# A change to a kernel

A Trainium2 kernel in Tile. Each change is traced through the code before it is run; then its result is given, and at the end why.

## The inputs

The reference program's inputs, by name, type and shape:

~~~text
L0_attn_x: float32 [16, 512, 128]
L0_attn_qkv_w: float32 [128, 128]
L0_attn_temp: float32 [16, 1]
L0_attn_out_w: float32 [128, 128]
L0_attn_out_b: float32 [128]
L0_ffn_W1: float32 [4, 128, 512]
L0_ffn_b1: float32 [4, 512]
L0_ffn_W2: float32 [4, 512, 128]
L0_ffn_b2: float32 [4, 128]
L0_ffn_Wg: float32 [128, 4]
L0_ffn_bg: float32 [4]
L1_attn_w_qkv: float32 [128, 384]
L1_attn_w_proj: float32 [128, 128]
L1_attn_b_proj: float32 [128]
L1_ffn_expert_sel: float32 [32, 128]
L1_ffn_keys: float32 [32, 128, 64]
L1_ffn_values: float32 [32, 64, 128]
~~~

## The kernel

This version passes the check below.

~~~python
from contextlib import ExitStack
import concourse.bass as bass
import concourse.tile as tile
from concourse import mybir
from concourse._compat import with_exitstack
from concourse.masks import make_identity
F32 = mybir.dt.float32
F32R = mybir.dt.float32r
BF16 = mybir.dt.bfloat16
I32 = mybir.dt.int32
AF = mybir.ActivationFunctionType
ALU = mybir.AluOpType
AX = mybir.AxisListType
PSUM = bass.MemoryType.PSUM
DRAM = bass.MemoryType.DRAM
P = 128
NB = 16
T = 4
N = T * P
H = 16
HD = 8
E0, NC0 = 4, 4
E1, NC1 = 32, 16
UE = P // E1
TOPK = 4
LN_EPS = 1e-5
SCALE = HD**-0.5
HR = 3 * HD
KS = 4 * HR
KM = KS + 8
NKZ = 4
VS = 16
BLK = 256
BT = BLK // P
GROUPS = (((0, 4), (4, 10), (10, 16)), ((0, 4), (4, 10), (10, 16)))
XG = 9
GM = max(b - a for k in GROUPS for a, b in k)
MAXBLK = GM * N // BLK + E0 - 1
RING = 5
AHEAD = 1
GATES = 4
STATS = 6
FILL = 1
LEAD_IN = 11
LEAD = 24
BANKS_GELU = {"p1": 3, "p2": 2, "acc": 1, "mi": 2}
BANKS = {"p1": 3, "p2": 3, "acc": 1, "mi": 1}
SHARED = {"pr0": "hs", "pr1": "hh", "onl": "rb", "stage": "hh", "rope": "hl"}
@with_exitstack
def macaron(ctx: ExitStack, tc: tile.TileContext, a: dict, out: bass.AP):
    nc = tc.nc
    vec, act, gps, sync = nc.vector, nc.scalar, nc.gpsimd, nc.sync
    const = ctx.enter_context(tc.tile_pool(name="const", bufs=1))
    work = ctx.enter_context(tc.tile_pool(name="work", bufs=1))
    dram = ctx.enter_context(tc.tile_pool(name="dram", bufs=1, space=DRAM))
    pools = {"work": work, "const": const}
    banks = {}
    def share_psum(**bufs):
        if banks:
            pools["psum_stack"].close()
        stack = pools["psum_stack"] = ctx.enter_context(ExitStack())
        pools["ps"] = stack.enter_context(tc.tile_pool(name="ps", bufs=1, space=PSUM, reuse_waits="tile"))
        banks.update(bufs)
    share_psum(**BANKS_GELU)
    def psum(tag, shape=(P, N), dtype=F32):
        return pools["ps"].tile(list(shape), dtype, tag=tag, name=tag, bufs=banks[tag])
    def sb(tag, shape=(P, N), dtype=F32, bufs=1, pool="work"):
        return pools[pool].tile(list(shape), dtype, tag=SHARED.get(tag, tag), name=tag, bufs=bufs)
    def bc(ap, shape):
        return ap.to_broadcast(list(shape))
    def mm(out_, lhsT, rhs, start, stop):
        nc.tensor.matmul(out_, lhsT=lhsT, rhs=rhs, start=start, stop=stop)
    def mm3(out_, w, xs, start=True, stop=True):
        mm(out_, w[1], xs[0], start, False)
        mm(out_, w[0], xs[1], False, False)
        mm(out_, w[0], xs[0], False, stop)
    x = []
    def load_x(b):
        xb = const.tile([P, T, P], F32, tag=f"x{b}", name=f"x{b}")
        sync.dma_start(out=xb, in_=a["x"][b].rearrange("(p t) d -> p t d", t=T))
        x.append(xb)
    def held(name, shape, src, dtype=F32, pool="const"):
        t = sb(name, shape, dtype, pool=pool)
        sync.dma_start(out=t, in_=src)
        return t
    def split(name, cols, src, pool="const"):
        parts = [sb(name + p, (P, cols), F32R, pool=pool) for p in "hl"]
        for c in range(0, cols, N):
            w = min(N, cols - c)
            st = sb("stage", bufs=RING)[:, :w]
            sync.dma_start(out=st, in_=src[:, c : c + w])
            hi, lo = (p[:, c : c + w] for p in parts)
            act.copy(hi, st)
            vec.tensor_tensor(lo, st, hi, ALU.subtract)
        return parts
    def swap_pool(old, new, side):
        if old:
            stacks[old].close()
        stacks[new] = ctx.enter_context(ExitStack())
        pools[new] = stacks[new].enter_context(
            tc.tile_pool(name=new, bufs=1, side=side, reuse_waits="tile")
        )
    stacks = {}
    swap_pool(None, "lanes", "left")
    swap_pool(None, "early", "right")
    for b in range(*GROUPS[0][0]):
        load_x(b)
    ident = const.tile([P, P], F32, tag="ident", name="ident")
    make_identity(nc, ident)
    identb = const.tile([P, P], BF16, tag="identb", name="identb")
    vec.tensor_copy(identb, ident)
    identr = const.tile([P, P], F32R, tag="identr", name="identr")
    vec.tensor_copy(identr, ident)
    mhalf = const.tile([P, T], F32, tag="mhalf", name="mhalf")
    gps.memset(mhalf, -0.5)
    wg = held("wg", (P, E0), a["wg"])
    bg = held("bg", (P, E0), a["bg"])
    rank = held("rank", (P, E0), a["rank"])
    below = held("below", (P, P), a["below"], BF16)
    ones = held("ones", (P, P), a["ones"], BF16)
    onesf = held("onesf", (P, T * NB), a["onesf"])
    starts = held("starts", (P, MAXBLK), a["starts"])
    b1 = held("b1", (P, NC0, E0), a["b1"])
    b2 = held("b2", (P, E0), a["b2"])
    b2h = const.tile([P, E0], F32, tag="b2h", name="b2h")
    vec.tensor_scalar(b2h, b2, 0.5, None, ALU.mult)
    zero = sb("yrow", (P, BLK), bufs=2, pool="early")
    vec.memset(zero, 0.0)
    nblk = lambda k, g: (GROUPS[k][g][1] - GROUPS[k][g][0]) * N // BLK + E0 - 1
    rows_in, rows_out = [], []
    for g in range(max(len(k) for k in GROUPS)):
        n = max(nblk(k, g) for k in range(2) if g < len(GROUPS[k]))
        rows_in.append(dram.tile([n * BLK, P], F32, tag=f"rin{g}", name=f"rin{g}"))
        rows_out.append(dram.tile([n * BLK, P], F32, tag=f"rout{g}", name=f"rout{g}"))
    def clear(g, lo, hi):
        sync.dma_start(
            out=rows_in[g][lo * BLK : hi * BLK, :].rearrange("(p r) d -> p r d", p=P),
            in_=bc(zero.rearrange("p (r d) -> p r d", d=P)[:, :1, :], (P, (hi - lo) * BLK // P, P)),
        )
    w1s = dram.tile([E0, P, 2, NC0 * P], F32, tag="w1s", name="w1s")
    def stash(e):
        st = sb("stage", bufs=RING)
        sync.dma_start(out=st, in_=a["w1"][e])
        hi = sb("hs", dtype=F32R, bufs=RING)
        act.copy(hi, st)
        lo = sb("hl", dtype=F32R, bufs=RING)
        vec.tensor_tensor(lo, st, hi, ALU.subtract)
        yield
        for i, part in enumerate((hi, lo)):
            sync.dma_start(out=w1s[e, :, i, :], in_=part.bitcast(F32))
    def normed(bs, who, where, eng=None):
        most, *small = {"s": (STATS, F32, 2, "lanes"), "g": (GATES, F32, 2, "early")}.get(who, (1, F32, 2))
        n = len(bs)
        st = sb(who + "st", (P, most, T, 6), *small)
        mv = sb(who + "mv", (P, most, T, 2), *small)
        for i, b in enumerate(bs):
            for t in range(T):
                vec.bn_stats(st[:, i, t, :], x[b][:, t, :])
                vec.bn_aggr(mv[:, i, t, :], st[:, i, t, :])
        rs = sb(who + "rs", (P, most, T), *small)
        vec.tensor_scalar(rs[:, :n, :], mv[:, :n, :, 1], LN_EPS, None, ALU.add)
        gps.tensor_tensor(rs[:, :n, :], rs[:, :n, :], bc(mhalf[:, None, :], (P, n, T)), ALU.pow)
        yield
        xns = []
        for i, b in enumerate(bs):
            tag, bufs, pool = where(i)
            xn = sb(tag, (P, T, P), bufs=bufs, pool=pool)
            for t in range(T):
                (eng or vec).tensor_scalar(
                    xn[:, t, :], x[b][:, t, :], mv[:, i, t, 0:1], rs[:, i, t : t + 1], ALU.subtract, ALU.mult
                )
            xns.append(xn)
        return xns
    def turned(xn, ring="mi"):
        tp = psum(ring, xn.shape)
        for t in range(xn.shape[1]):
            nc.tensor.transpose(tp[:, t, :], xn[:, t, :], ident)
        return tp.rearrange("p t d -> p (t d)")
    def halves(tp, tags, bufs=1, pool="work"):
        xh = sb(tags[0], tp.shape, F32R, bufs, pool)
        act.copy(xh, tp)
        xl = sb(tags[1], tp.shape, F32R, bufs, pool)
        vec.tensor_tensor(xl, tp, xh, ALU.subtract)
        return xh, xl
    def add_back(b, yt, ring="mi"):
        tp = psum(ring, (P, T, P))
        for t in range(T):
            nc.tensor.transpose(tp[:, t, :], yt[:, t * P : (t + 1) * P], ident)
        vec.tensor_tensor(x[b], tp, x[b], ALU.add)
    def abreast(gens):
        gens = list(gens)
        while gens:
            gens = [g for g in gens if next(g, StopIteration) is not StopIteration]
            yield
    def staggered(gens):
        gens, live = list(gens), []
        while gens or live:
            live += gens[:1]
            del gens[:1]
            live = [g for g in live if next(g, StopIteration) is not StopIteration]
            yield
    groups = {}
    rows = {}
    def gates(k, g, bs):
        lo, hi = GROUPS[k][g]
        if bs[0] == lo:
            groups[k, g] = {"oh": sb("oh", (P, T * GM, E0), BF16, bufs=4, pool="early")}
        oh = groups[k, g]["oh"]
        xns = yield from normed(bs, "g", lambda i: ("xg", XG, "early"))
        yield
        yield from abreast(gate(k, b, xn, oh[:, (b - lo) * T : (b - lo + 1) * T, :]) for b, xn in zip(bs, xns))
    def gate(k, b, xn, oh):
        rows[k, b] = xn
        xf = sb("xf", bufs=GATES, pool="early")
        act.copy(xf, turned(xn))
        yield
        lp = psum("mi", (P, T, E0))
        for t in range(T):
            mm(lp[:, t, :], xf[:, t * P : (t + 1) * P], wg, True, True)
        lg = sb("lg0", (P, T, E0), bufs=GATES, pool="early")
        vec.tensor_tensor(lg, lp, bc(bg[:, None, :], (P, T, E0)), ALU.add)
        yield
        mx = sb("mx0", (P, T), bufs=GATES, pool="early")
        vec.tensor_reduce(mx, lg, AX.X, ALU.max)
        eq = sb("eq0", (P, T, E0), bufs=GATES, pool="early")
        vec.tensor_tensor(eq, lg, bc(mx[:, :, None], (P, T, E0)), ALU.is_equal)
        rk = sb("rk0", (P, T, E0), bufs=GATES, pool="early")
        vec.tensor_tensor(rk, eq, bc(rank[:, None, :], (P, T, E0)), ALU.mult)
        mr = sb("mr0", (P, T), bufs=GATES, pool="early")
        vec.tensor_reduce(mr, rk, AX.X, ALU.max)
        vec.tensor_tensor(oh, rk, bc(mr[:, :, None], (P, T, E0)), ALU.is_equal)
    def place(k, g):
        lo, hi = GROUPS[k][g]
        n = (hi - lo) * T
        nb = nblk(k, g)
        oh = groups[k, g]["oh"][:, :n, :]
        flat = oh.rearrange("p n e -> p (n e)")
        cp = psum("mi", (P, 2, n, E0))
        mm(cp[:, 0, :, :].rearrange("p n e -> p (n e)"), ones, flat, True, True)
        mm(cp[:, 1, :, :].rearrange("p n e -> p (n e)"), below, flat, True, True)
        cnt = sb("cnt", (P, T * GM, E0), pool="early")[:, :n, :]
        vec.tensor_copy(cnt, cp[:, 0, :, :])
        off = sb("off", (P, T * GM, E0), pool="early")[:, :n, :]
        vec.tensor_tensor(off, cp[:, 1, :, :], cnt, ALU.subtract)
        cum = sb("cum", (P, E0, T * GM), pool="early")[:, :, :n]
        for e in range(E0):
            vec.tensor_tensor_scan(cum[:, e, :], onesf[:, :n], cnt[:, :, e], 0.0, ALU.mult, ALU.add)
        vec.tensor_tensor(off, off, cum.rearrange("p e n -> p n e"), ALU.add)
        al = sb("al", (P, E0), I32, pool="early")
        vec.tensor_scalar(al, cum[:, :, n - 1], float(BLK - 1), None, ALU.add)
        sh = BLK.bit_length() - 1
        vec.tensor_scalar(al, al, sh, sh, ALU.logical_shift_right, ALU.logical_shift_left)
        alf = sb("alf", (P, E0), pool="early")
        vec.tensor_copy(alf, al)
        st = sb("st", (P, E0), pool="early")
        vec.tensor_tensor_scan(st, onesf[:, :E0], alf, 0.0, ALU.mult, ALU.add)
        vec.tensor_tensor(st, st, alf, ALU.subtract)
        vec.tensor_tensor(off, off, bc(st[:, None, :], (P, n, E0)), ALU.add)
        vec.tensor_tensor(off, off, oh, ALU.mult)
        posf = sb("posf", (P, T * GM), pool="early")[:, :n]
        vec.tensor_reduce(posf, off, AX.X, ALU.add)
        pos = sb("pos", (P, T * GM), I32, bufs=4, pool="early")
        groups[k, g]["placed"] = vec.tensor_copy(pos[:, :n], posf)
        groups[k, g]["pos"] = pos
        ge = sb("ge", (P, MAXBLK, E0), pool="early")[:, :nb, :]
        vec.tensor_tensor(
            ge, bc(starts[:, :nb, None], (P, nb, E0)), bc(st[:, None, :], (P, nb, E0)), ALU.is_ge
        )
        ids = sb("ids", (P, MAXBLK), bufs=2, pool="early")
        vec.tensor_reduce(ids[:, :nb], ge, AX.X, ALU.add)
        idi = sb("idi", (P, MAXBLK), I32, bufs=4, pool="early")
        vec.tensor_scalar(idi[:, :nb], ids[:, :nb], -1.0, None, ALU.add)
        groups[k, g]["ids"] = idi
        vec.tensor_tensor(ge[:, :, : E0 - 1], ge[:, :, : E0 - 1], ge[:, :, 1:], ALU.subtract)
        bp = sb("bp", (P, MAXBLK, NC0 + 1, E0), pool="early")[:, :nb, :, :]
        for c in range(NC0):
            vec.tensor_tensor(bp[:, :, c, :], ge, bc(b1[:, None, c, :], (P, nb, E0)), ALU.mult)
        vec.tensor_tensor(bp[:, :, NC0, :], ge, bc(b2h[:, None, :], (P, nb, E0)), ALU.mult)
        bias = sb("bias", (P, MAXBLK, NC0 + 1), bufs=4, pool="early")
        vec.tensor_reduce(bias[:, :nb, :], bp, AX.X, ALU.add)
        groups[k, g]["bias"] = bias
    def scatter(k, g):
        lo, hi = GROUPS[k][g]
        pos = groups[k, g]["pos"]
        key = f"scatter{k}{g}"
        for b in range(lo, hi):
            for t in range(T):
                i = (b - lo) * T + t
                ins = gps.indirect_dma_start(
                    out=rows_in[g][:, :],
                    out_offset=bass.IndirectOffsetOnAxis(ap=pos[:, i : i + 1], axis=0),
                    in_=rows[k, b][:, t, :],
                    in_offset=None,
                ).ins
                if i:
                    tc.declare_no_dep(ins, group=key, reason="no two tokens have the same position")
                tc.add_to_no_dep_group(key, ins)
                yield
    def load_block(k, g, j):
        e = nc.values_load(
            groups[k, g]["ids"][0:1, j : j + 1],
            engines=[mybir.EngineType.SP],
            min_val=0,
            max_val=E0 - 1,
            skip_runtime_bounds_check_because="it counts which of the E0 experts start by then, less one",
        )
        xb = sb("xb", (P, BT, P), bufs=AHEAD + 1, pool="early")
        groups[k, g]["load"] = sync.dma_start(
            out=xb, in_=rows_in[g][j * BLK : (j + 1) * BLK, :].rearrange("(p t) d -> p t d", t=BT)
        )
        w1 = sb("bw1", (P, 2, NC0 * P), F32R, bufs=AHEAD + 1, pool="early")
        sync.dma_start(out=w1.bitcast(F32), in_=w1s[bass.ds(e, 1)].rearrange("o p k n -> p (o k) n"))
        w2 = sb("bw2", (P, NC0 * P), bufs=AHEAD + 1, pool="early")
        sync.dma_start(out=w2, in_=a["w2"][bass.ds(e, 1)].rearrange("o p n -> p (o n)"))
        return halves(turned(xb, "p2"), ("bxh", "bxl"), AHEAD + 1, "early"), (w1[:, 0, :], w1[:, 1, :]), w2
    def block(k, g, j, xs, w1, w2):
        bias = groups[k, g]["bias"]
        acc = psum("acc", (P, BLK))
        for c in range(NC0):
            hp = psum("p1", (P, BLK))
            mm3(hp, [m[:, c * P : (c + 1) * P] for m in w1], xs)
            hs = sb("hs", (P, BLK), bufs=RING)
            act.activation(hs, hp, AF.Gelu, bias=bias[:, j, c : c + 1])
            mm(acc, w2[:, c * P : (c + 1) * P], hs, c == 0, c == NC0 - 1)
        yt = sb("ysT", (P, BT, P), bufs=2, pool="early")
        act.activation(
            yt.rearrange("p t d -> p (t d)"), acc, AF.Identity, bias=bias[:, j, NC0 : NC0 + 1], scale=0.5
        )
        yr = sb("yrow", (P, BT, P), bufs=2, pool="early")
        vec.tensor_copy(yr, turned(yt, "p2").rearrange("p (t d) -> p t d", t=BT))
        sync.dma_start(out=rows_out[g][j * BLK : (j + 1) * BLK, :].rearrange("(p t) d -> p t d", t=BT), in_=yr)
    def blocks(k, g, due=()):
        n = nblk(k, g)
        due = list(due)
        for j in range(n + AHEAD):
            if len(due) <= j < n:
                due.append(load_block(k, g, j))
            if j >= AHEAD:
                block(k, g, j - AHEAD, *due.pop(0))
    def gather(k, g, b):
        pos = groups[k, g]["pos"]
        for t in range(T):
            i = (b - GROUPS[k][g][0]) * T + t
            gps.indirect_dma_start(
                out=x[b][:, t, :],
                out_offset=None,
                in_=rows_out[g][: nblk(k, g) * BLK, :],
                in_offset=bass.IndirectOffsetOnAxis(ap=pos[:, i : i + 1], axis=0),
                compute_op=ALU.add,
            )
    def stats(bs):
        xns = yield from normed(bs, "s", lambda i: lane_ring(i, 0))
        yield
        yield from abreast(stat(*c) for c in zip(bs, xns, range(STATS)))
    def lane_ring(lane, i):
        if lane < 2:
            return f"s{i}", 2, "work"
        if lane < 4:
            return ("hh", "hl")[lane - 2], RING, "work"
        return f"f{lane}{i}", 1, "lanes"
    def stat(b, xn, lane):
        def buf(tag, shape=(P, N), dtype=F32):
            if tag in ("s0", "s1", "s2", "s3", "s4"):
                ring, bufs, pool = lane_ring(lane, int(tag[1]))
                return sb(ring, shape, dtype, bufs, pool)
            return sb(tag, shape, dtype, STATS, "lanes")
        tp = turned(xn)
        xh = buf("s1", dtype=F32R)
        act.copy(xh, tp)
        xl = buf("s2", dtype=F32R)
        vec.tensor_tensor(xl, tp, xh, ALU.subtract)
        xs = (xh, xl)
        yield
        wp = psum("mi")
        mm3(wp, wtok, xs)
        wsq = buf("s4")
        ss = buf("ss", (P, 1))
        act.activation(wsq, wp, AF.Square, accum_out=ss)
        w = buf("s3")
        vec.tensor_copy(w, wp)
        yield
        rn = buf("rn", (P, 1))
        vec.tensor_scalar(rn, ss, 1e-24, None, ALU.max)
        vec.reciprocal(rn, rn)
        hn = buf("hn", (P, H))
        vec.tensor_scalar(hn, headt, rn, None, ALU.mult)
        yield
        sp = psum("mi", (P, T, H))
        for t in range(T):
            mm(sp[:, t, :], wsq[:, t * P : (t + 1) * P], hn, True, True)
        mx = buf("mxs", (P, T))
        vec.tensor_reduce(mx, sp, AX.X, ALU.max)
        ex = buf("exs", (P, T, H))
        vec.tensor_tensor(ex, sp, bc(mx[:, :, None], (P, T, H)), ALU.subtract)
        act.activation(ex, ex, AF.Exp)
        yield
        den = buf("dens", (P, T))
        vec.tensor_reduce(den, ex, AX.X, ALU.add)
        rden = buf("rdens", (P, T))
        vec.reciprocal(rden, den)
        pi = buf("pi", (P, T, H))
        vec.tensor_tensor(pi, ex, bc(rden[:, :, None], (P, T, H)), ALU.mult)
        pix = buf("s0", (P, T * H, HD))
        vec.tensor_copy(pix, bc(pi.rearrange("p t h -> p (t h)")[:, :, None], (P, T * H, HD)))
        yield
        tp = turned(pix.rearrange("p (t h) d -> p t (h d)", t=T))
        pit = buf("s2")
        spi = buf("spi", (P, 1))
        act.activation(pit, tp, AF.Copy, accum_out=spi)
        prod = buf("s1")
        dr = buf("dr", (P, 1))
        vec.scalar_tensor_tensor(prod, pit, 1.0, wsq, ALU.mult, ALU.mult, accum_out=dr)
        rp = buf("rp", (P, 1))
        vec.tensor_scalar(rp, spi, 1e-8, None, ALU.add)
        vec.reciprocal(rp, rp)
        at = buf("at", (P, 1))
        vec.tensor_scalar(at, dr, rp, 1.0, ALU.mult, ALU.add)
        vec.reciprocal(at, at)
        ot = buf("s4")
        vec.scalar_tensor_tensor(ot, w, at, pit, ALU.mult, ALU.mult)
        yield
        yp = psum("mi")
        mm(yp, wout, ot, True, True)
        yt = buf("s1")
        act.activation(yt, yp, AF.Identity, bias=bout, scale=-1.0)
        yield
        add_back(b, yt)
    relu_in = {}
    def relu_prep(b):
        (xn,) = yield from normed((b,), "r", lambda i: ("s0", 2, "work"))
        yield
        tp = turned(xn)
        xs = halves(tp, ("s1", "s2"), 2)
        xf = sb("s4", bufs=2)
        act.copy(xf, tp)
        yield
        lp = psum("mi", (P, T, E1))
        for t in range(T):
            mm(lp[:, t, :], xf[:, t * P : (t + 1) * P], wsel, True, True)
        g = sb("g", (P, T, E1 + TOPK))
        vec.memset(g[:, :, E1:], -1.0)
        act.activation(g[:, :, :E1], lp, AF.Sigmoid)
        yield
        top = sb("top", (P, T, 8))
        rest = sb("rest", (P, T, E1 + TOPK))
        for t in range(T):
            vec.max(top[:, t, :], g[:, t, :E1])
        vec.memset(top[:, :, TOPK:], -1.0)
        yield
        for t in range(T):
            vec.match_replace(rest[:, t, :], top[:, t, :], g[:, t, :], 0.0)
        yield
        gf = sb("gf", (P, T, E1))
        vec.tensor_tensor(gf, g[:, :, :E1], rest[:, :, :E1], ALU.subtract)
        gs = sb("gs", (P, T, 3, E1), BF16)
        vec.tensor_copy(gs[:, :, 0, :], gf)
        vec.tensor_tensor(gf, gf, gs[:, :, 0, :], ALU.subtract)
        vec.tensor_copy(gs[:, :, 1, :], gf)
        vec.tensor_tensor(gs[:, :, 2, :], gf, gs[:, :, 1, :], ALU.subtract)
        yield
        tp = psum("mi", (3 * E1, N), BF16)
        for t in range(T):
            nc.tensor.transpose(tp[:, t * P : (t + 1) * P], gs[:, t, :, :].rearrange("p k e -> p (k e)"), identb)
        gt = sb("gt", (3 * E1, N), BF16)
        act.copy(gt, tp)
        yield
        gp = psum("mi")
        mm(gp, sel1, gt, True, True)
        gate_ = sb("s3", bufs=2)
        act.copy(gate_, gp)
        relu_in[b] = (xs, gate_)
    def relu(b, hurried):
        xs, gate_ = relu_in.pop(b)
        acc = psum("acc")
        for c in range(NC1):
            hp = psum("p1")
            mm3(hp, [w[:, c * P : (c + 1) * P] for w in keys], xs)
            hg = sb("hs", bufs=RING)
            vec.scalar_tensor_tensor(hg, hp, 0.0, gate_, ALU.max, ALU.mult)
            hh = sb("hh", dtype=F32R, bufs=RING)
            act.copy(hh, hg)
            hl = sb("hl", dtype=F32R, bufs=RING)
            (vec if hurried or c % 4 == 3 else gps).tensor_tensor(hl, hg, hh, ALU.subtract)
            mm3(acc, [w[:, c * P : (c + 1) * P] for w in vals], (hh, hl), c == 0, c == NC1 - 1)
            yield
        yt = sb("yt", bufs=2)
        act.activation(yt, acc, AF.Copy, scale=0.5)
        add_back(b, yt, "p2")
    def store(b):
        sync.dma_start(out=out[b].rearrange("(p t) d -> p t d", t=T), in_=x[b])
    pads = {}
    def make_pads():
        swap_pool("early", "late", "right")
        late = pools["late"]
        pat = late.tile([P, 4], F32, tag="pat", name="pat")
        sync.dma_start(out=pat, in_=a["pat"])
        for i in range(2):
            t = late.tile([P, T, H + 1, VS], F32, tag=f"v{i}", name=f"v{i}")
            gps.memset(t, 0.0)
            gps.memset(t[:, :, :, HD : HD + 1], 1.0)
            pads[f"v{i}"] = t
            yield
        for i in range(NKZ):
            for j in range(4):
                t = late.tile([KM, N], F32R, tag=f"kz{i}{j}", name=f"kz{i}{j}")
                gps.memset(t[:KS, :].bitcast(F32), 0.0)
                vec.tensor_copy(t[KS:KM, :], bc(pat[KS:KM, j : j + 1], (KM - KS, N)))
                pads[f"kz{i}{j}"] = t
                yield
    ready = {}
    def attn_prep(b):
        (xn,) = yield from normed((b,), "a", lambda i: ("s0", 2, "work"), eng=gps)
        yield
        xs = halves(turned(xn), ("s4", "s0"), 2)
        yield
        d = ready[b] = {}
        for n in ("q", "k"):
            t12 = []
            for part, tab in ((n, wts["cos"]), (n + "s", wts["sin"])):
                pp = psum("mi")
                mm3(pp, wts[part], xs)
                t = sb("rope", bufs=RING)
                vec.tensor_tensor(t, pp, tab, ALU.mult)
                t12.append(t)
                yield
            f = t12[0]
            gps.tensor_tensor(f, f, t12[1], ALU.add)
            h = sb("qkh", dtype=F32R, bufs=2, pool="late")
            act.copy(h, f)
            lo = sb("qkl", dtype=F32R, pool="late")
            gps.tensor_tensor(lo, f, h, ALU.subtract)
            dt = dram.tile([H, HR, N], F32, tag=f"{n}d", name=f"{n}d", bufs=2)
            for i, s in enumerate((h, h, lo) if n == "q" else (h, lo, h)):
                gps.dma_start(out=dt[:, i * HD : (i + 1) * HD, :], in_=s.bitcast(F32))
            d[n] = dt
            yield
        vp = pads[f"v{b % 2}"]
        wv = wts["v"]
        vps = psum("mi", (P, T, P))
        for t in range(T):
            tok = slice(t * P, (t + 1) * P)
            mm(vps[:, t, :], xs[1][:, tok], wv[0], True, False)
            mm(vps[:, t, :], xs[0][:, tok], wv[1], False, False)
            mm(vps[:, t, :], xs[0][:, tok], wv[0], False, True)
        for t in range(T):
            act.copy(vp[:, t, :H, :HD], vps[:, t, :].rearrange("p (h d) -> p h d", d=HD))
    units = {}
    def load_unit(u):
        b, g = divmod(u, 4)
        d = ready[b]
        qt = sb("qt", (KM, N), F32R, bufs=NKZ, pool="late")
        sync.dma_start(out=qt[:KS, :].bitcast(F32), in_=d["q"][4 * g : 4 * g + 4].rearrange("h r n -> (h r) n"))
        kz = []
        for j in range(4):
            t = pads[f"kz{u % NKZ}{j}"]
            sync.dma_start(out=t[HR * j : HR * (j + 1), :].bitcast(F32), in_=d["k"][4 * g + j])
            kz.append(t)
        units[u] = qt, kz
    def maxima(u):
        qt, kz = units[u]
        mneg = sb("mneg", (P, T, 4), bufs=3, pool="late")
        for t in range(T):
            for j in range(4):
                sp = psum("p1")
                mm(sp, qt[:KS, t * P : (t + 1) * P], kz[j][:KS, :], True, True)
                vec.tensor_reduce(mneg[:, t, j : j + 1], sp, AX.X, ALU.max, negate=True)
                if t < T - 1 or j < 3:
                    yield
        mh = sb("mh", (P, T, 4, 2), F32R, bufs=3, pool="late")
        vec.tensor_copy(mh[:, :, :, 0], mneg)
        vec.tensor_tensor(mh[:, :, :, 1], mneg, mh[:, :, :, 0], ALU.subtract)
        tp = psum("mi", (8, N), F32R)
        for t in range(T):
            nc.tensor.transpose(tp[:, t * P : (t + 1) * P], mh[:, t, :, :].rearrange("p j k -> p (j k)"), identr)
        act.copy(qt[KS:KM, :], tp)
        yield
    behind = []
    accs = {}
    def score(u, kt, j):
        qt, kz = units[u]
        sp = psum("p2")
        mm(sp, kz[j][:KM, kt * P : (kt + 1) * P], qt[:KM, :], True, True)
        pr = sb(f"pr{kt % 2}", bufs=RING)
        act.activation(pr, sp, AF.Exp, scale=SCALE)
        behind.append((u, kt, j, pr))
    def products(od):
        four = behind[:4]
        del behind[:4]
        u, kt = four[0][:2]
        b, g = divmod(u, 4)
        if kt == 0:
            accs[u] = psum("acc")
        acc = accs[u]
        with tc.manual_schedule(engines={mybir.EngineType.PE}):
            for *_, j, pr in reversed(four):
                vh = pads[f"v{b % 2}"][:, kt, 4 * g + j : 4 * g + j + 2, :].rearrange("p h d -> p (h d)")
                mm(acc[32 * j : 32 * j + 32, :], vh, pr, kt == 0, kt == T - 1)
        if kt == T - 1:
            os = sb("os", bufs=2, pool="late")
            act.copy(os, accs.pop(u))
            act.dma_start(out=od[b][g], in_=os)
    def attn_end(b, od):
        rows_ = od.rearrange("g (j r) n -> (g j) r n", r=32)
        ov = sb("ov", pool="late")
        gps.dma_start(out=ov, in_=rows_[:, :HD, :])
        den = sb("den", (P, N // HD), pool="late")
        gps.dma_start(out=den, in_=rows_[:, HD, :].rearrange("h (c w) -> h c w", c=HD))
        vec.reciprocal(den, den)
        rd = dram.tile([H, N], F32, tag="rd", name="rd", bufs=2)
        gps.dma_start(out=rd.rearrange("h (c w) -> h c w", c=HD), in_=den)
        rb = sb("rb", pool="late")
        gps.dma_start(out=rb, in_=bc(rd[:, None, :], (H, HD, N)))
        gps.tensor_tensor(ov, ov, rb, ALU.mult)
        oh = sb("onh", dtype=F32R, pool="late")
        act.copy(oh, ov)
        ol = sb("onl", dtype=F32R, pool="late")
        gps.tensor_tensor(ol, ov, oh, ALU.subtract)
        yield
        yp = psum("mi")
        mm3(yp, wts["proj"], (oh, ol))
        yt = sb("yt", bufs=2)
        act.activation(yt, yp, AF.Identity, bias=wts["bproj"])
        yield
        add_back(b, yt)
    def run(gen):
        for _ in gen:
            pass
    def abreast_of(group, most):
        lo, hi = group
        n = -(-(hi - lo) // most)
        cuts = [lo + (hi - lo) * i // n for i in range(n + 1)]
        return [range(p, q) for p, q in zip(cuts, cuts[1:])]
    def relus(hurried=0, after=None, beside=(), from_=0):
        beside = iter(beside)
        run(relu_prep(0))
        yield
        for b in range(NB):
            prep = relu_prep(b + 1) if b + 1 < NB else iter(())
            for _ in relu(b, b < hurried):
                next(prep, None)
                if b >= from_:
                    next(beside, None)
            run(prep)
            if after:
                after(b)
            yield
        run(beside)
    nk = [len(k) for k in GROUPS]
    run(abreast(gates(0, 0, (b,)) for b in range(*GROUPS[0][0])))
    place(0, 0)
    clear(0, 0, rows_in[0].shape[0] // BLK)
    run(scatter(0, 0))
    hold = ExitStack()
    hold.enter_context(tc.issue_after(groups[0, 0]["placed"].ins))
    stashed = [stash(e) for e in range(E0)]
    for gen in stashed:
        next(gen)
    for b in range(GROUPS[0][0][1], NB):
        load_x(b)
    run(abreast(stashed))
    due = [load_block(0, 0, 0)]
    with tc.issue_after(groups[0, 0]["load"].ins):
        for g in range(1, len(rows_in)):
            clear(g, 0, rows_in[g].shape[0] // BLK)
    wtok = split("wtok", P, a["wtok"])
    temp = held("temp", (P, H), a["temp"])
    heads = held("heads", (P, H), a["heads"])
    headt = const.tile([P, H], F32, tag="headt", name="headt")
    vec.tensor_tensor(headt, heads, temp, ALU.mult)
    wout = held("wout", (P, P), a["wout"])
    bout = held("bout", (P, 1), a["bout"])
    wsel = held("wsel", (P, E1), a["wsel"])
    sel1 = held("sel1", (3 * E1, P), a["sel1"], BF16)
    def gathered(k, g):
        for b in range(*GROUPS[k][g]):
            gather(k, g, b)
    carry = []
    for g in range(1, nk[0]):
        for bs in abreast_of(GROUPS[0][g], GATES):
            run(abreast([gates(0, g, bs)] + carry))
            carry = []
        place(0, g)
        carry = [scatter(0, g)]
    hold.close()
    for g in range(nk[0]):
        if g == nk[0] - 1:
            run(abreast(carry))
            carry = []
        blocks(0, g, due)
        due = ()
        last = None
        for bs in abreast_of(GROUPS[0][g], STATS):
            for b in bs:
                gather(0, g, b)
            run(abreast([stats(bs)] + carry + ([gates(1, g, last)] if last else [])))
            carry, last = [], bs
        for bs in abreast_of((last[0], last[-1] + 1), GATES):
            run(gates(1, g, bs))
        place(1, g)
        carry = [scatter(1, g)]
    run(abreast(carry))
    swap_pool("lanes", "weights", "left")
    keys = split("keys", NC1 * P, a["keys"], pool="weights")
    vals = split("vals", NC1 * P, a["vals"], pool="weights")
    nu, ns = 4 * NB, 64 * NB
    agenda = {}
    wts = {}
    ods = {}
    maxs = (s for u in range(nu) for s in maxima(u))
    taken = 0
    loaded = 0
    def spread(gen, steps):
        for s in steps:
            agenda.setdefault(s, []).append(gen)
    def load_to(n):
        nonlocal loaded
        while loaded < min(n, nu):
            load_unit(loaded)
            loaded += 1
    def take(n):
        nonlocal taken
        while taken < min(n, ns):
            next(maxs, None)
            taken += 1
    def lead_in():
        yield from make_pads()
        for n in ("q", "qs", "k", "ks", "v", "proj"):
            wts[n] = split("w" + n, P, a["w" + n], pool="late")
            yield
        for n, shape in (("bproj", (P, 1)), ("cos", (P, N)), ("sin", (P, N))):
            wts[n] = held(n, shape, a[n], pool="late")
        for b in range(1, NB):
            spread(attn_prep(b), [64 * b - 100 + 4 * i for i in range(9)] + [64 * b - 48])
        for _ in attn_prep(0):
            yield
            yield
        for s in sorted(k for k in agenda if k < 0):
            for gen in agenda[s]:
                next(gen, None)
            yield
        load_to(NKZ - 1)
        yield
        for n in range(0, LEAD, 2):
            take(n + 2)
            yield
    first = relus(FILL, beside=lead_in(), from_=LEAD_IN)
    for g in range(nk[1]):
        if g == nk[1] - 1:
            next(first)
        blocks(1, g)
        if g == nk[1] - 1:
            share_psum(**BANKS)
            for _ in range(FILL):
                next(first)
        gathered(1, g)
    run(first)
    for s in range(ns):
        u, n = divmod(s, 16)
        if s % 64 == 0:
            ods[s // 64] = dram.tile([4, P, N], F32, tag="od", name="od", bufs=2)
        score(u, *divmod(n, 4))
        for gen in agenda.get(s, ()):
            next(gen, None)
        if n == 2:
            load_to(u + NKZ)
        take(s + 1 + LEAD)
        if len(behind) > 7:
            products(ods)
            if (s - 7) % 64 == 60:
                spread(attn_end((s - 7) // 64, ods[(s - 7) // 64]), (s + 1, s + 25, s + 28))
        if s == ns - 48:
            second = relus(after=store)
            next(second)
    while behind:
        products(ods)
    end = attn_end(NB - 1, ods[NB - 1])
    next(end)
    for s in sorted(k for k in agenda if k >= ns):
        for gen in agenda[s]:
            next(gen, None)
    next(second)
    run(end)
    run(second)
def _constants():
    import ml_dtypes
    import numpy as np
    f = np.float32
    inv = f(1.0) / f(10000.0) ** (np.arange(0, HD, 2, dtype=f) / f(HD)) * f(3.0)
    ang = np.arange(N, dtype=f)[:, None] * inv[None, :]
    tabs = []
    for v, sign in ((np.cos(ang), 1.0), (np.sin(ang), -1.0)):
        v = v.astype(f).reshape(P, T, HD // 2, 1) * np.array([sign, 1.0], f)
        v = v.reshape(P, T, HD).transpose(2, 1, 0).reshape(HD, N)
        tabs.append(np.tile(v, (H, 1)))
    sel1 = np.zeros((3, E1, P), f)
    for e in range(E1):
        sel1[:, e, e * UE : (e + 1) * UE] = 1.0
    heads = np.zeros((P, H), f)
    heads[np.arange(P), np.arange(P) // HD] = 1.0
    pat = np.zeros((P, 4), f)
    for j in range(4):
        pat[KS + 2 * j : KS + 2 * j + 2, j] = 1.0
    return {
        "cos": tabs[0],
        "sin": tabs[1],
        "below": np.triu(np.ones((P, P), f), 1).astype(ml_dtypes.bfloat16),
        "ones": np.ones((P, P), ml_dtypes.bfloat16),
        "onesf": np.ones((P, T * NB), f),
        "starts": np.tile(np.arange(MAXBLK, dtype=f) * BLK, (P, 1)),
        "sel1": sel1.reshape(3 * E1, P).astype(ml_dtypes.bfloat16),
        "heads": heads,
        "pat": pat,
        "rank": np.tile(np.arange(E0, 0, -1, dtype=f), (P, 1)),
    }
def kernel(**inputs):
    import numpy as np
    import concourse.bacc as bacc
    from concourse.bass_utils import run_bass_kernel_spmd
    v = {k: np.asarray(t) for k, t in inputs.items()}
    wqkv = v["L1_attn_w_qkv"].reshape(P, 3, P)
    swapped = wqkv.reshape(P, 3, P // 2, 2)[:, :, :, ::-1].reshape(P, 3, P)
    laid = {
        "x": v["L0_attn_x"],
        "wtok": v["L0_attn_qkv_w"].T,
        "temp": np.broadcast_to(v["L0_attn_temp"].reshape(1, H), (P, H)),
        "wout": v["L0_attn_out_w"].T,
        "bout": v["L0_attn_out_b"].reshape(P, 1),
        "w1": v["L0_ffn_W1"],
        "b1": v["L0_ffn_b1"].reshape(E0, NC0, P).transpose(2, 1, 0),
        "w2": v["L0_ffn_W2"].reshape(E0, NC0, P, P).transpose(0, 2, 1, 3).reshape(E0, P, NC0 * P),
        "b2": v["L0_ffn_b2"].T,
        "wg": v["L0_ffn_Wg"],
        "bg": np.broadcast_to(v["L0_ffn_bg"].reshape(1, E0), (P, E0)),
        "wq": wqkv[:, 0],
        "wqs": swapped[:, 0],
        "wk": wqkv[:, 1],
        "wks": swapped[:, 1],
        "wv": wqkv[:, 2],
        "wproj": v["L1_attn_w_proj"],
        "bproj": v["L1_attn_b_proj"].reshape(P, 1),
        "wsel": v["L1_ffn_expert_sel"].T,
        "keys": v["L1_ffn_keys"].reshape(E1, P, NC1, UE).transpose(1, 2, 0, 3).reshape(P, NC1 * P),
        "vals": v["L1_ffn_values"].reshape(E1, NC1, UE, P).transpose(0, 2, 1, 3).reshape(P, NC1 * P),
        **_constants(),
    }
    nc = bacc.Bacc("TRN2", target_bir_lowering=False, num_devices=1)
    arrays, aps = {}, {}
    for name, t in laid.items():
        t = np.ascontiguousarray(t)
        arrays[f"in_{name}"] = t
        aps[name] = nc.dram_tensor(f"in_{name}", t.shape, mybir.dt.from_np(t.dtype), kind="ExternalInput").ap()
    out = nc.dram_tensor("out", (NB, N, P), F32, kind="ExternalOutput").ap()
    with tile.TileContext(nc, schedule_with_timeline_sim=True) as tc:
        macaron(tc, aps, out)
    r = run_bass_kernel_spmd(nc, [arrays], core_ids=[0])
    return r.results[0]["out"]
~~~

## The check

Each version is built for the chip and then run in the instruction-level simulator with its race detector on. The run must end, and the outputs must be finite and agree with the reference within bounds. A version can fail by a data race, a semaphore race, a deadlock, NaN or inf, wrong values, a read of memory that it has not written, or a refusal by the build. The simulator fills memory that was never written with NaN and refuses most reads of bytes that still belong to an earlier tile. Tile gives a tile its slot at its first write; tiles of one tag take their slots in the order in which the code first writes them, while other ready work may be reordered; a deadlock over slots is found when the kernel is built.

## Change 1, to the kernel above

~~~diff
--- before.py
+++ after.py
@@ -37,7 +37,9 @@
 GM = max(b - a for k in GROUPS for a, b in k)
 MAXBLK = GM * N // BLK + E0 - 1
 RING = 5
-AHEAD = 1
+AHEAD = 2
+CLEAR = 3
+PAIR = 2
 GATES = 4
 STATS = 6
 FILL = 1
@@ -137,21 +139,16 @@
             out=rows_in[g][lo * BLK : hi * BLK, :].rearrange("(p r) d -> p r d", p=P),
             in_=bc(zero.rearrange("p (r d) -> p r d", d=P)[:, :1, :], (P, (hi - lo) * BLK // P, P)),
         )
-    w1s = dram.tile([E0, P, 2, NC0 * P], F32, tag="w1s", name="w1s")
+    w1s = sb("w1s", (P, E0, 2, NC0 * P), F32R, pool="early")
     def stash(e):
         st = sb("stage", bufs=RING)
         sync.dma_start(out=st, in_=a["w1"][e])
-        hi = sb("hs", dtype=F32R, bufs=RING)
-        act.copy(hi, st)
-        lo = sb("hl", dtype=F32R, bufs=RING)
-        vec.tensor_tensor(lo, st, hi, ALU.subtract)
-        yield
-        for i, part in enumerate((hi, lo)):
-            sync.dma_start(out=w1s[e, :, i, :], in_=part.bitcast(F32))
+        act.copy(w1s[:, e, 0, :], st)
+        vec.tensor_tensor(w1s[:, e, 1, :], st, w1s[:, e, 0, :], ALU.subtract)
     def normed(bs, who, where, eng=None):
-        most, *small = {"s": (STATS, F32, 2, "lanes"), "g": (GATES, F32, 2, "early")}.get(who, (1, F32, 2))
+        most, *small = {"s": (PAIR, F32, 4, "lanes"), "g": (GATES, F32, 3, "early")}.get(who, (1, F32, 2))
         n = len(bs)
-        st = sb(who + "st", (P, most, T, 6), *small)
+        st = sb(who + "st", (P, most, T, 6), F32, 1, *small[2:])
         mv = sb(who + "mv", (P, most, T, 2), *small)
         for i, b in enumerate(bs):
             for t in range(T):
@@ -208,8 +205,8 @@
         oh = groups[k, g]["oh"]
         xns = yield from normed(bs, "g", lambda i: ("xg", XG, "early"))
         yield
-        yield from abreast(gate(k, b, xn, oh[:, (b - lo) * T : (b - lo + 1) * T, :]) for b, xn in zip(bs, xns))
-    def gate(k, b, xn, oh):
+        yield from abreast(gate(k, g, b, xn, oh[:, (b - lo) * T : (b - lo + 1) * T, :]) for b, xn in zip(bs, xns))
+    def gate(k, g, b, xn, oh):
         rows[k, b] = xn
         xf = sb("xf", bufs=GATES, pool="early")
         act.copy(xf, turned(xn))
@@ -228,7 +225,8 @@
         vec.tensor_tensor(rk, eq, bc(rank[:, None, :], (P, T, E0)), ALU.mult)
         mr = sb("mr0", (P, T), bufs=GATES, pool="early")
         vec.tensor_reduce(mr, rk, AX.X, ALU.max)
-        vec.tensor_tensor(oh, rk, bc(mr[:, :, None], (P, T, E0)), ALU.is_equal)
+        ins = vec.tensor_tensor(oh, rk, bc(mr[:, :, None], (P, T, E0)), ALU.is_equal)
+        groups[k, g].setdefault("chosen", []).append(ins)
     def place(k, g):
         lo, hi = GROUPS[k][g]
         n = (hi - lo) * T
@@ -309,7 +307,9 @@
             out=xb, in_=rows_in[g][j * BLK : (j + 1) * BLK, :].rearrange("(p t) d -> p t d", t=BT)
         )
         w1 = sb("bw1", (P, 2, NC0 * P), F32R, bufs=AHEAD + 1, pool="early")
-        sync.dma_start(out=w1.bitcast(F32), in_=w1s[bass.ds(e, 1)].rearrange("o p k n -> p (o k) n"))
+        sync.dma_start(
+            out=w1.bitcast(F32), in_=w1s.bitcast(F32)[:, bass.ds(e, 1), :, :].rearrange("p o k n -> p (o k) n")
+        )
         w2 = sb("bw2", (P, NC0 * P), bufs=AHEAD + 1, pool="early")
         sync.dma_start(out=w2, in_=a["w2"][bass.ds(e, 1)].rearrange("o p n -> p (o n)"))
         return halves(turned(xb, "p2"), ("bxh", "bxl"), AHEAD + 1, "early"), (w1[:, 0, :], w1[:, 1, :]), w2
@@ -329,14 +329,18 @@
         yr = sb("yrow", (P, BT, P), bufs=2, pool="early")
         vec.tensor_copy(yr, turned(yt, "p2").rearrange("p (t d) -> p t d", t=BT))
         sync.dma_start(out=rows_out[g][j * BLK : (j + 1) * BLK, :].rearrange("(p t) d -> p t d", t=BT), in_=yr)
-    def blocks(k, g, due=()):
+    def blocks(k, g, beside=()):
         n = nblk(k, g)
-        due = list(due)
+        due = []
+        beside = iter(beside)
         for j in range(n + AHEAD):
-            if len(due) <= j < n:
+            if j < n:
                 due.append(load_block(k, g, j))
+                with tc.issue_after(groups[k, g]["load"].ins):
+                    next(beside, None)
             if j >= AHEAD:
                 block(k, g, j - AHEAD, *due.pop(0))
+        run(beside)
     def gather(k, g, b):
         pos = groups[k, g]["pos"]
         for t in range(T):
@@ -348,10 +352,11 @@
                 in_offset=bass.IndirectOffsetOnAxis(ap=pos[:, i : i + 1], axis=0),
                 compute_op=ALU.add,
             )
-    def stats(bs):
-        xns = yield from normed(bs, "s", lambda i: lane_ring(i, 0))
-        yield
-        yield from abreast(stat(*c) for c in zip(bs, xns, range(STATS)))
+    def stats(g, bs, first):
+        xns = yield from normed(bs, "s", lambda i: lane_ring(first + i, 0))
+        yield
+        yield from abreast(stat(*c) for c in zip(bs, xns, range(first, STATS)))
+        yield from gates(1, g, bs)
     def lane_ring(lane, i):
         if lane < 2:
             return f"s{i}", 2, "work"
@@ -648,20 +653,20 @@
     nk = [len(k) for k in GROUPS]
     run(abreast(gates(0, 0, (b,)) for b in range(*GROUPS[0][0])))
     place(0, 0)
-    clear(0, 0, rows_in[0].shape[0] // BLK)
-    run(scatter(0, 0))
-    hold = ExitStack()
-    hold.enter_context(tc.issue_after(groups[0, 0]["placed"].ins))
-    stashed = [stash(e) for e in range(E0)]
-    for gen in stashed:
-        next(gen)
     for b in range(GROUPS[0][0][1], NB):
         load_x(b)
-    run(abreast(stashed))
-    due = [load_block(0, 0, 0)]
-    with tc.issue_after(groups[0, 0]["load"].ins):
-        for g in range(1, len(rows_in)):
-            clear(g, 0, rows_in[g].shape[0] // BLK)
+    clear(0, 0, rows_in[0].shape[0] // BLK)
+    ahead = [gates(0, 1, bs) for bs in abreast_of(GROUPS[0][1], GATES)]
+    for i, gen in enumerate(ahead):
+        with tc.issue_after(groups[0, 0]["chosen"][1].ins if i == 0 else groups[0, 0]["placed"].ins):
+            next(gen)
+    run(scatter(0, 0))
+    with tc.issue_after(groups[0, 0]["placed"].ins):
+        for e in range(E0):
+            stash(e)
+        for gen in ahead:
+            run(gen)
+    place(0, 1)
     wtok = split("wtok", P, a["wtok"])
     temp = held("temp", (P, H), a["temp"])
     heads = held("heads", (P, H), a["heads"])
@@ -674,28 +679,24 @@
     def gathered(k, g):
         for b in range(*GROUPS[k][g]):
             gather(k, g, b)
-    carry = []
-    for g in range(1, nk[0]):
-        for bs in abreast_of(GROUPS[0][g], GATES):
-            run(abreast([gates(0, g, bs)] + carry))
-            carry = []
-        place(0, g)
-        carry = [scatter(0, g)]
-    hold.close()
+    blocks(0, 0, beside=(clear(g, j, min(j + CLEAR, n)) for g in (1, 2) for n in (rows_in[g].shape[0] // BLK,) for j in range(0, n, CLEAR)))
+    run(scatter(0, 1))
+    for bs in abreast_of(GROUPS[0][2], GATES):
+        run(gates(0, 2, bs))
+    place(0, 2)
+    carry = [scatter(0, 2)]
     for g in range(nk[0]):
         if g == nk[0] - 1:
             run(abreast(carry))
             carry = []
-        blocks(0, g, due)
-        due = ()
-        last = None
+        if g:
+            blocks(0, g)
         for bs in abreast_of(GROUPS[0][g], STATS):
             for b in bs:
                 gather(0, g, b)
-            run(abreast([stats(bs)] + carry + ([gates(1, g, last)] if last else [])))
-            carry, last = [], bs
-        for bs in abreast_of((last[0], last[-1] + 1), GATES):
-            run(gates(1, g, bs))
+            run(abreast(carry))
+            carry = []
+            run(abreast(stats(g, bs[i : i + PAIR], i) for i in range(0, len(bs), PAIR)))
         place(1, g)
         carry = [scatter(1, g)]
     run(abreast(carry))
~~~

### Trace

**Step 1. The hunks, in order.**
- Constants: `AHEAD` 1→2, new `CLEAR = 3`, `PAIR = 2`. `xb`, `bw1`, `bw2`, `bxh`, `bxl` go to 3 slots.
- `w1s` moves from DRAM to SBUF in "early" (16384 B per partition). `stash` is now a plain function writing it directly.
- `normed`: `st` tiles get one slot, `smv`/`srs` four, `gmv`/`grs` three.
- `gates`/`gate`: pass `g` and record `chosen`.
- `load_block`: `w1` is read from SBUF at a register-held expert.
- `blocks`: `beside` replaces `due`.
- `stats(g, bs, first)`: works on a pair, then runs `gates(1, g, bs)` itself.
- Prologue: group 1 gates start early, clears run beside `blocks(0, 0)`.
- Main loop: `run(abreast(stats(g, bs[i : i + PAIR], i) ...))`.

**Step 2. Space.** Tags rounded to 32 B:
- const: x 32768, the rest 4512, giving 37280.
- work: `hs`, `hh`, `hl` 30720; `s0`–`s4` 20480; `yt` 4096; the small tiles 4032; giving 59328.
- lanes: `f4*`, `f5*` 20480; the rest 5760; giving 26240.
- early: `w1s` 16384, `xg` 18432, `xf` 8192, `bw1` 12288, `bw2` 6144, `xb` 3072, `bxh`/`bxl` 6144, `yrow` and `ysT` 4096, the rest about 7616; giving 82368.

With lanes the sum is 205216. When "weights" (4 × 8192 = 32768) replaces lanes while early is open it is 211744. The Trainium skill's SBUF page gives about 208 KiB usable, about 212,800 B. The margin is about 1,100 B, so the sum fits, though hidden overhead of the allocator is not visible.

**Step 3. `w1s` in SBUF.** Who writes it before the first read? `stash(e)` writes parts 0 and 1 for e = 0..3, and `load_block(0, 0, 0)` is traced after that. The source pattern `w1s.bitcast(F32)[:, bass.ds(e, 1), :, :]` keeps partitions in dim 0 and selects 1024 contiguous fp32 elements. It flattens to [P, 2, 512], the destination's shape. The dynamic range 0..3 stays inside the tile. ScalarE and VectorE writing F32R to SBUF is what the old `hi`/`lo` did. This place closes.

**Step 4. `normed` arguments.** For "s", `small` is `[F32, 4, "lanes"]`, so `st` gets `F32, 1, "lanes"`. For "r", `small[2:]` is empty and the pool defaults to work. Pairs fit `most = PAIR = 2`; gates with up to three blocks fit `GATES = 4`.
Initially four one-block `gates(0, 0, ...)` run abreast with three `gmv` slots. The fourth `bn_aggr` waits for the `xn` of b0. That write needs only `gmv` 0, `grs` 0 and a free `xg`, so ready work passes it and no cycle forms.

**Step 5. Prologue order.** `chosen[1]` is the oh instruction for b1 and exists once the first `run` ends. `abreast_of((4, 10), 4)` gives 4..6 and 7..9. The first generator creates `groups[0, 1]` before the second starts. The vector instructions placed behind `chosen[1]` or `placed` are not needed by either, so those edges point one way. `ahead` generators are then run one after the other, three blocks each.

**Step 6. `xg` with 9 slots.** Blocks 0..3 take 1–4 and group 1 takes 5–10; number 10 needs number 1, freed by `scatter(0, 0)`. Group 2 takes 11–16, needing 2–7, freed by scatters of groups 0 and 1. Gates (1,0) take 17–20, needing 8–11; number 11 is freed by `scatter(0, 2)`, carried and run before the stats. Gates (1,1) take 21–26, needing 12–17; number 17 is freed by `scatter(1, 0)`. The ring supplies each of these.

**Step 7. Clears.** In `blocks(0, 0)` there are 4·512/256 + 3 = 11 loads. Groups 1 and 2 have 15 blocks each, so five clears each of three blocks, ten in all. All are emitted before `scatter(0, 1)`. `zero` is a `yrow` tile with 2 slots and is still read by clears traced after `block` 0 and later. The other slot serves `yr` of block 0 and of the blocks after it until the last clear, at j = 9. Can `yr` 1 take a slot? The ring frees whichever tile is done, and `yr` 0 is released after its store. Even if it waited for `zero`, the clears wait only on SP loads of `xb`; that of j = 9 needs the `xb` slot freed by the transposes of j = 6, whose "p2" tile follows tiles that are copied into earlier `yr`, which would in turn need `yrow` slots. By the free-pool reading one slot circulates and this closes; a strict rotation would make a cycle, but that behaviour is not printed.

**Step 8. Stats of group 0.** `abreast_of((0, 4), 6)` gives range(0, 4), so pairs (0,1) and (2,3) with lanes 0,1 and 2,3. Lane 2 makes ten tiles in the five-slot `hh`: `pix` reuses `xn`, `pit` `xh`, `prod` `xl`, `ot` `wsq`, `yt` `w`, each dead by then. Then `gates(1, 0, ...)` runs for both pairs together: four `xf`, with four slots. This trip has room.

**Step 9. Stats of group 1.** `bs` is range(4, 10), with pairs (4,5), (6,7), (8,9). Do the three stay in lockstep? Each has `normed`'s yield, one yield, the same number of `stat` rounds, then `gates` with the same yields. They do, so all reach `gate` in one round. That round traces, for b = 4..9:
`xf = sb("xf", ..., bufs=GATES, pool="early")`, `act.copy(xf, turned(xn))`.
The next round traces `lp = psum("mi", (P, T, E0))` and the matmuls reading `xf`.

So the "mi" order is tp4, tp5, tp6, tp7, tp8, tp9, lp4, ..., lp9. The "xf" order is xf4 .. xf9. `xf` has four slots and "mi" has two (`BANKS_GELU`).

Can xf8 get a slot? xf4..xf7 hold all four. The first release needs one of lp4..lp7, the only readers. lp4 must have its first write after tp9's, by the tag's code order. With tp8 and tp9 in the two banks, lp4 needs one of them released. tp8 is released by `act.copy(xf8, tp8)`, which needs an xf slot. tp9 is released by the copy to xf9, which needs another xf slot and follows xf8. Hence:
xf8 → release of xf4 → lp4 → release of tp8 or tp9 → copy into xf8 or xf9 → xf8.

Could reordering escape it? lp4 cannot go before tp8 and tp9 in its own tag, and no other instruction releases an xf tile. The cycle holds on every schedule.

**Step 10. Was it bounded before?** The old code called `gates` only on ranges cut by `abreast_of(..., GATES)`, three blocks at a time, or on `last`. `last` was always None, as six blocks form one cut of `STATS`. The change removes that limit: `yield from gates(1, g, bs)` multiplies a pair by three generators. Group 2 (10..15) repeats the same pattern.

**Step 11. Other tags in that round.** `lg0`, `eq0`, `rk0` also have four slots for six blocks. lg8 waits for the b4 reductions, which need no further "mi" tile, so they drain. `gmv` has three slots for three generators.

**Step 12. Weighing.** The space margin is thin but sums under the limit, and the `yrow` question depends on slot choice. The `xf`/"mi" cycle is certain and lies in slot allocation, which the build performs before anything is simulated. The forecast is a deadlock found while building, at the gates of layer 1, group 1.

Verdict before the run: it deadlocks (chance of passing: 4 in 100).

### Result

The version deadlocked.

~~~text
DeadlockException: Deadlock detected!
Tile g_8288 (needed by I-8289, InstMemset from kernel.py::446) is waiting for a slot of tag 'g' (without tag= or offset=, a tile's tag is its name) of pool 'work' (bufs=1); all of that tag's slots are held by g_7370.
Tile mi_3862 (needed by I-3863, InstMatmult from kernel.py::74) is waiting for a slot of tag 'mi' (without tag= or offset=, a tile's tag is its name) of pool 'ps' (bufs=2); all of that tag's slots are held by mi_3849, mi_3856.
Tile xf_3848 (needed by I-3854, InstTensorCopy from kernel.py::212) is waiting for a slot of tag 'xf' (without tag= or offset=, a tile's tag is its name) of pool 'early' (bufs=4); all of that tag's slots are held by xf_3820, xf_3827, xf_3834, xf_3841.
Tile rmv_8571 (needed by I-8573, InstBNStatsAggregate from kernel.py::156) is waiting for a slot of tag 'rmv' (without tag= or offset=, a tile's tag is its name) of pool 'work' (bufs=2); all of that tag's slots are held by rmv_7337, rmv_8216.
Tile rst_8853 (needed by I-8855, InstBNStats from kernel.py::155) is waiting for a slot of tag 'rst' (without tag= or offset=, a tile's tag is its name) of pool 'work' (bufs=1); all of that tag's slots are held by rst_8570.
If the tiles on a line above must be live at the same time, raise bufs= for their tag or give some of them another tag.
  line 854, in kernel: with tile.TileContext(nc, schedule_with_timeline_sim=True) as tc:
~~~

## Trying a fix

Step 9 found it: xf_3848 is xf8, behind xf_3820 to xf_3841; mi_3849 and mi_3856 are tp8 and tp9; mi_3862 is lp4. A repair must trace early `lp` matmuls before the fifth `xf`; two more slots exceed step 2's margin, so offset the pairs.

~~~diff
--- before.py
+++ after.py
@@ -697,5 +697,5 @@
             run(abreast(carry))
             carry = []
-            run(abreast(stats(g, bs[i : i + PAIR], i) for i in range(0, len(bs), PAIR)))
+            run(staggered(stats(g, bs[i : i + PAIR], i) for i in range(0, len(bs), PAIR)))
         place(1, g)
         carry = [scatter(1, g)]
~~~

`staggered` starts each pair one round later, older pairs first. `lp4` and `lp5` are traced before `xf6`, and all of `lp4` to `lp7` before or in the round of `xf8`, ahead of it. Four slots then suffice. The pairs keep their own lane rings, and no space is added. Remaining risks are the thin SBUF margin and a race or wrong value the deadlock hid; `yrow` is absent from the message, so passing is likely. Chance of passing: 82 in 100.

The patched version passed the check.

The pass bears out the lockstep cycle, and in the patched order the check finds no other fault; the patched version was not run on a chip. The patch cures the fault by giving up the pairs' lockstep; it keeps the rest of the change. "A repair must trace early" is too strong: the `xf` copies could also go into lane buffers that are dead by then, as `lane_ring` offers.

## Why change 1 failed

The deciding rule is given with the check: tiles of one tag are first written in code order, so the fifth block's transpose and the sixth's stay ahead of the first logit tile in "mi", however other work is reordered. Before the change, no round in layer 1 opened more than four blocks' `xf`, because `gates` ran alone on cuts made with `GATES`, the same number as the slots.

On a chip. The build stops while the instructions are being ordered, so no program exists and nothing reaches a chip.

The trace in hindsight. The forecast was right, and step 9 decided it.

Step 10 has false words: "only on ranges cut by `abreast_of(..., GATES)`, three blocks at a time". The first passing kernel also ran `gates(0, 0, (b,))` for four blocks abreast, and `abreast_of` with `GATES` leaves layer 1's group 0 as one cut of four. The old maximum was four, equal to the `xf` slots. "`last` was always None" holds only where the loop tests `if last`; after the loop it holds the cut, whose ends go to `abreast_of`.

Step 2's doubt about space is settled: the patched version adds no tile and no slot, and it passes. Step 7 rested on a guess about slot choice; the patched version keeps that code and passes, so `yrow` makes no deadlock here.

To carry over. When generators with a yield between writing and reading a ring tile are newly run abreast, count the tiles of that ring that the code writes before the first read that can release one, against its slots. If they exceed the slots, check whether the reader's output shares a tag with the tiles that feed the ring.
